# A change to a kernel

A Trainium2 kernel in raw Bass. Each change is traced through the code before it is run; then its result is given, and at the end why.

## The inputs

From the reference program:

~~~python
kernel_name = 'mk_dlrm_tower_d1_rec_r8_8ffcb0'
~~~

The reference program's inputs, by name, type and shape:

~~~text
dense_ctx: float32 [512, 16]
ids: int32 [512, 40]
tbl_0: float32 [1250, 16]
tbl_1: float32 [1250, 16]
tbl_2: float32 [125000, 16]
tbl_3: float32 [1250, 16]
tbl_4: float32 [1250, 16]
tbl_5: float32 [125000, 16]
tbl_6: float32 [12500, 16]
tbl_7: float32 [1000, 16]
tbl_8: float32 [1250, 16]
tbl_9: float32 [1250, 16]
tbl_10: float32 [1000, 16]
tbl_11: float32 [125000, 16]
tbl_12: float32 [125000, 16]
tbl_13: float32 [12500, 16]
tbl_14: float32 [12500, 16]
tbl_15: float32 [125000, 16]
tbl_16: float32 [1000, 16]
tbl_17: float32 [1250, 16]
tbl_18: float32 [12500, 16]
tbl_19: float32 [1250, 16]
tbl_20: float32 [1250, 16]
tbl_21: float32 [1000, 16]
tbl_22: float32 [1250, 16]
tbl_23: float32 [12500, 16]
tbl_24: float32 [1000, 16]
tbl_25: float32 [1250, 16]
tbl_26: float32 [125000, 16]
tbl_27: float32 [1000, 16]
tbl_28: float32 [1250, 16]
tbl_29: float32 [12500, 16]
tbl_30: float32 [125000, 16]
tbl_31: float32 [125000, 16]
tbl_32: float32 [1250, 16]
tbl_33: float32 [1250, 16]
tbl_34: float32 [1000, 16]
tbl_35: float32 [125000, 16]
tbl_36: float32 [125000, 16]
tbl_37: float32 [125000, 16]
tbl_38: float32 [125000, 16]
tbl_39: float32 [1250, 16]
W_top1: float32 [400, 512]
b_top1: float32 [512]
W_top2: float32 [512, 256]
b_top2: float32 [256]
W_top3: float32 [256, 1]
L0_rec_k0: float32 [128, 40, 40]
L0_rec_k1: float32 [128, 128, 40]
L0_rec_k2: float32 [128, 128, 40]
~~~

## The kernel

This version passes the check below. Lines that stand in the diff are not repeated here, as marked.

~~~python
import concourse.bass as bass
from concourse import mybir
from contextlib import ExitStack
B, M, D, O = 512, 40, 16, 128
P = 128
BT = B // P
GROUP = 512
GPB = P * D // GROUP
TPG = GROUP // P
SB = P // D
NTILES = B * D // P
MT = 65
MH = M + 1
KD = M // 2 + 1
# ... lines 15 to 68 stand in the diff
    AX = mybir.AxisListType
    ctx = ExitStack()
    where = {}
    with ctx:
        def sb(name, shape, dt=f32):
            t = ctx.enter_context(nc.sbuf_tensor(name, shape, dt))
            row = 4
            for n in shape[1:]:
                row *= n
            where[name] = nc.sbuf_base - -(-row // 32) * 32
            return t
        def over(home, name, shape, dt=f32, skip=0):
            return nc.alloc_sbuf_tensor_at(name, shape, dt, offset=where[home] + skip)
        def bank(name):
            return ctx.enter_context(nc.psum_tensor(name, [P, BANK], f32))
        def sem(name):
            return ctx.enter_context(nc.semaphore(name))
# ... lines 86 to 104 stand in the diff
        z0 = sb("z0", [P, B])
# ... lines 106 to 114 stand in the diff
        w3s = sb("w3s", [P, H2 // P])
# ... lines 116 to 149 stand in the diff
            "out_ready", "stored")]
        block = ctx.enter_context(nc.Block())
        def over_b_tiles(eng, body):
            with eng.Fori(0, BT - 1) as u:
# ... lines 154 to 170 stand in the diff
            sp.dma_start(w0a[:, :], k0a).then_inc(s_w0, 16)
            sp.dma_start(w0b[:, :], k0b).then_inc(s_w0, 16)
            sp.dma_start(k2s[:, :, :], k2.rearrange("h (m o) -> h m o", o=O)).then_inc(s_k2, 16)
# ... lines 174 to 186 stand in the diff
            sp.wait_ge(s_out, 16)
        @block.gpsimd
        def _(pool):
            def take_ids(t):
                nc.gpsimd.tensor_copy(idx_now[:, :], idx[:, t, :]).then_inc(s_idxnow, 1)
                pool.wait_ge(s_idxnow, t + 1)
            def gather(fields):
                for m in fields:
                    nc.gpsimd.indirect_dma_start(
                        x0g[:, m, :], None, tables[m],
                        bass.IndirectOffsetOnAxis(ap=idx_now[:, m:m + 1], axis=0)).then_inc(s_gather, 16)
            pool.wait_ge(s_idx, 16)
            take_ids(0)
            gather(range(M))
# ... lines 201 to 275 stand in the diff
            def copy_G(T):
                act.wait_ge(s_G, T + 3)
# ... lines 278 to 294 stand in the diff
                    for p in range(TPG * NCH):
                        j, c = p // NCH, p % NCH
                        tile = slot * TPG + j
                        T = u * (GPB * TPG) + tile
                        if OWNER[c] == "A":
                            if rank(c) == 1:
                                act.wait_ge(s_chain, STT * T + MB)
# ... lines 302 to 308 stand in the diff
                                ins = nc.scalar.activation(
                                    scaled[:, rank(c) - 1, i * O:(i + 1) * O],
                                    Y[(NCH * tile + c) % YB][:, i * O:(i + 1) * O], ACT.Copy,
                                    scale=xtok[slot % 2][:, j, m:m + 1])
                            ins.then_inc(s_yA, 1)
                        for step in steps_at(slot, last, p):
                            prep(step, u, slot)
                        if c == G_AT:
                            copy_G(T - 1)
            over_b_tiles(act, body)
            copy_G(NTILES - 1)
            act.wait_ge(s_z2, 1)
            nc.scalar.activation(z2[:, :], X1[:, :], ACT.Copy).then_inc(s_z2s, 1)
            act.wait_ge(s_mlp, 9 * 16)
            for i in range(H1 // P):
                act.wait_ge(s_h1, i + 1)
# ... lines 325 to 363 stand in the diff
                                            ALU.subtract).then_inc(s_x1lo, 1)
# ... lines 365 to 399 stand in the diff
                    for p in range(TPG * NCH):
                        j, c = p // NCH, p % NCH
                        tile = slot * TPG + j
# ... lines 403 to 410 stand in the diff
                                m, n = c * MB + i, (rank(c) - 1) * MB + i
# ... lines 412 to 442 stand in the diff
                    if q == 0:
# ... lines 444 to 479 stand in the diff
                    pe.wait_ge(s_x1lo, u * GPB + slot + 1)
                    if slot == 0:
                        pe.wait_ge(s_k1lo, NCH)
                    hi, lo = x1hi[slot % 2], x1lo[slot % 2]
                    for p in range(TPG * NCH):
                        j, c = p // NCH, p % NCH
                        tile = slot * TPG + j
                        T = u * (GPB * TPG) + tile
                        Tf, cf = (T, c - YB) if c >= YB else (T - 1, c - YB + NCH)
                        if OWNER[cf] == "A":
                            pe.wait_ge(s_yA, NA * (Tf + 1) + rank(cf))
                        else:
                            pe.wait_ge(s_chain, STT * (Tf + 1) + MB * rank(cf))
                        y = Y[(NCH * tile + c) % YB][:, :]
                        tok, cols = slice(j * P, (j + 1) * P), slice(c * BANK, (c + 1) * BANK)
                        nc.tensor.matmul(y, hi[:, tok], k1lo[:, cols], start=True, stop=False)
                        nc.tensor.matmul(y, hi[:, tok], k1hi[:, cols], start=False, stop=False)
                        nc.tensor.matmul(y, lo[:, tok], k1hi[:, cols], start=False, stop=True).then_inc(s_y, 1)
                        for step in steps_at(slot, last, p):
                            prep(step, u, slot)
                        if c == G_AT:
                            make_G(T - 1, (tile - 1) % 2)
            over_b_tiles(pe, body)
            make_G(NTILES - 1, (NTILES - 1) % 2)
            pe.wait_ge(s_mlp, 9 * 16)
            pe.wait_ge(s_chain, STT * (NTILES + 1))
            pe.wait_ge(s_yA, NA * (NTILES + 1))
            pe.wait_ge(s_x1free, BT * GPB)
            for i in range(H1 // P):
                o = slice(i * P, (i + 1) * P)
                nc.tensor.matmul(Y[i][:, :], w1s[0][:, o], z0[:, :], start=True, stop=False)
                nc.tensor.matmul(Y[i][:, :], w1cs[:, o], ctxs[:, :], start=False, stop=False)
            pe.wait_ge(s_k2, 16)
            pe.wait_ge(s_Gout, NTILES + 2)
            for i in range(H1 // P):
                nc.tensor.matmul(Y[i][:, :], w1s[1][:, i * P:(i + 1) * P], G[:, M, SB:], start=False, stop=False)
            for m in range(M):
                ins = nc.tensor.matmul(X1[:, :], k2s[:, m, :], G[:, m, SB:], start=(m == 0), stop=(m == M - 1))
            ins.then_inc(s_z2, 1)
            pe.wait_ge(s_z2s, 1)
            for i in range(H1 // P):
                nc.tensor.matmul(Y[i][:, :], w1s[2][:, i * P:(i + 1) * P], z2[:, :], start=False,
                                 stop=True).then_inc(s_h1, 1)
# ... lines 523 to 529 stand in the diff
            for k in range(H2 // P):
                pe.wait_ge(s_h2s, k + 1)
                ins = nc.tensor.matmul(GB[0:1, :], w3s[:, k:k + 1], h2[:, k, :], start=(k == 0),
                                       stop=(k == H2 // P - 1))
# ... lines 534 to 547 stand in the diff
    from concourse.bass_utils import run_bass_kernel_spmd
    a = {n: np.asarray(v) for n, v in inputs.items()}
    k0 = a["L0_rec_k0"].transpose(1, 2, 0)
    h = np.arange(M)
    k0a = np.zeros((KC, M, NC0, O), np.float32)
    k0b = np.zeros((KC, M, NC0, O), np.float32)
    for k in range(KD):
# ... lines 555 to 561 stand in the diff
        "k0a": k0a.reshape(PR, NC0 * O), "k0b": k0b.reshape(PR, NC0 * O),
        "k1": a["L0_rec_k1"].transpose(1, 2, 0).reshape(O, M * O),
        "k2": a["L0_rec_k2"].transpose(1, 2, 0).reshape(O, M * O),
# ... lines 565 to 579 stand in the diff
~~~

## The check

Each version is built for the chip and then run in the instruction-level simulator with its race detector on. The run must end, and the outputs must be finite and agree with the reference within bounds. A version can fail by a data race, a semaphore race, a deadlock, NaN or inf, wrong values, a read of memory that it has not written, or a refusal by the build. The simulator fills memory that was never written with NaN and refuses most reads of bytes that still belong to an earlier tile.

## Change 1, to the kernel above

~~~diff
--- before.py
+++ after.py
@@ -15,54 +15,55 @@
 KC = 3
 NC0 = KD // KC
 PR = KC * M
-LO = 64
-XR = LO + M
+ROLLS = M + KC * NC0 - 1
+NR = 4
 BANK = 512
 MB = BANK // O
 NCH = M // MB
-YB = 4
+YB = 5
 OWNER = "ADADADADAD"
 NA, ND = OWNER.count("A"), OWNER.count("D")
 STT = ND * MB
-FOLDS = NA - 1
+FOLDS = NA - 2
+MERGE = 3
 CTX = 16
 H1, H2 = 512, 256
-AT = {"a3": 8, "xtok": 11, "x1": 36}
-AT.update({f"xt{q}": 2 * q for q in range(4)})
-for c_ in range(NC0):
-    AT.update({f"roll{c_}": 10 + 7 * c_ // 2, f"ph{c_}": 10 + 7 * c_ // 2, f"pl{c_}": 12 + 7 * c_ // 2,
-               f"l0_{c_}": 14 + 7 * c_ // 2})
-GATHER_TILES = 11
-FINISH_AT, G_AT = 3, 6
+XT_SLOT = 2
+XT_AT = (28, 31, 34, 37)
+XTOK_AT, PROD_AT, PROD_APART, L0_LAG = 3, 4, 4.5, 3
+GATHER_TILES = 10
+GATHER_EARLY = 11
+MERGE_AT = (5, 7, 7)
+G_AT = 9
+def position(step):
+    if step == "xtok":
+        return XTOK_AT
+    if step == "x1":
+        return position(f"l0_{NC0 - 1}") + 1
+    if step[:2] == "xt":
+        return XT_AT[int(step[2:])]
+    kind, c = step[:-1], int(step[-1])
+    return int(PROD_AT + PROD_APART * c) + (L0_LAG if kind == "l0_" else 0)
+def prep_steps(slot, last=False):
+    if last and slot == GPB - 1:
+        return []
+    names = [f"xt{q}" for q in range(4)] * (slot in (-1, XT_SLOT) and not last)
+    names += ["xtok"] + [f"{kind}{c}" for kind in ("prod", "l0_") for c in range(NC0)] + ["x1"]
+    if slot == -1:
+        return names
+    return sorted(names, key=position)
 def rank(c):
     return OWNER[:c + 1].count(OWNER[c])
-def prep_steps(with_xt):
-    names = [f"xt{q}" for q in range(4)] * with_xt + ["a3", "xtok"]
-    for step in ("roll", "ph", "pl", "l0_"):
-        names += [f"{step}{c}" for c in range(NC0)]
-    names.append("x1")
-    return sorted(names, key=lambda n: AT[n])
-def g_odd(slot):
-    return (slot + 1) % 2
-def empties(step):
-    if step in ("a3", "xtok"):
-        return "A"
-    return "D" if step[:2] == "xt" or step[:4] == "roll" else None
 def sel_use(u, slot, step):
-    uses = [n for n in prep_steps(slot in (-1, GPB - 1)) if empties(n)]
-    i = uses.index(step)
-    g = u * GPB + slot + 1 if slot >= 0 else 0
-    xts = 4 * (u + 1) if slot >= 0 else 0
-    base = {"A": 2 * g, "D": xts + NC0 * g}
-    count = {w: base[w] + sum(empties(n) == w for n in uses[:i + 1]) for w in "AD"}
-    bank = (slot + 1 + i) % 2
-    if i >= 2:
-        w = empties(uses[i - 2])
-        former = (w, base[w] + sum(empties(n) == w for n in uses[:i - 1]))
-    else:
-        former = ("D", base["D"] - 1 + i) if slot >= 0 else None
-    return bank, xts + 9 * g + i + 1, count, former
-def build(nc, ids, tables, k0a, k0b, k1, k2, ctxT, w1, w1c, b1, w2, b2, w3, selw_in, ident_in, mask_in, out):
+    if slot < 0:
+        return 4 if step == "xtok" else int(step[2:])
+    if step == "xtok":
+        return 5 + 8 * u + slot + 4 * (slot > XT_SLOT)
+    return 5 + 8 * u + XT_SLOT + 1 + int(step[2:])
+def chunk(u, slot, c):
+    k = NC0 * (slot + 1) + c
+    return GPB * NC0 * u + k, k % NR, GPB * NC0 // NR * u + k // NR
+def build(nc, ids, tables, k0a, k0b, k1, k2, ctxT, w1, w1c, b1, w2, b2, w3, ident_in, mask_in, scratch, out):
     f32, f32r, i32 = mybir.dt.float32, mybir.dt.float32r, mybir.dt.int32
     ALU = mybir.AluOpType
     ACT = mybir.ActivationFunctionType
@@ -86,19 +87,15 @@
         idx = sb("idx", [P, BT, M], i32)
         idx_now = sb("idx_now", [P, M], i32)
         x0g = sb("x0g", [P, MT, D])
-        XT = sb("XT", [XR, P * D], f32r)
+        XT = sb("XT", [MT, P * D])
         A3 = sb("A3", [P, GROUP])
-        prod = sb("prod", [P, GROUP])
-        prodhi = [sb(f"prodhi{i}", [PR, GROUP], f32r) for i in range(2)]
-        prodlo = sb("prodlo", [PR, GROUP], f32r)
+        pairs = [sb(f"pairs{i}", [P, GROUP]) for i in range(NR)]
         x1hi = [sb(f"x1hi{i}", [P, GROUP], f32r) for i in range(2)]
         x1lo = [sb(f"x1lo{i}", [P, GROUP], f32r) for i in range(2)]
         xtok = [sb(f"xtok{i}", [P, TPG, M]) for i in range(2)]
         scaled = sb("scaled", [P, NA, BANK])
-        fold = sb("fold", [P, BANK])
-        scaled_sum = [sb(f"scaled_sum{i}", [P, O]) for i in range(2)]
-        chain = sb("chain", [P, MB, O])
-        chain_sum = sb("chain_sum", [P, O])
+        fold = [sb(f"fold{i}", [P, BANK]) for i in range(2)]
+        chain = [sb(f"chain{i}", [P, BANK]) for i in range(2)]
         x2 = [sb(f"x2_{i}", [P, O]) for i in range(2)]
         diag = [sb(f"diag{i}", [P, MH, SB]) for i in range(2)]
         G = sb("G", [P, MH, SB + B])
@@ -106,9 +103,7 @@
         k1hi = sb("k1hi", [P, M * O], f32r)
         k1lo = sb("k1lo", [P, M * O], f32r)
         k2s = sb("k2s", [P, M, O])
-        w0hi = sb("w0hi", [PR, NC0 * O], f32r)
-        w0lo = sb("w0lo", [PR, NC0 * O], f32r)
-        selw = sb("selw", [XR, (NC0 + 1) * PR], f32r)
+        w0 = sb("w0", [PR, NC0 * O])
         ident = sb("ident", [P, P])
         mask = sb("mask", [P, SB])
         credit = sb("credit", [1, 8])
@@ -116,34 +111,35 @@
         b1s = sb("b1s", [P, H1 // P])
         b2s = sb("b2s", [P, H2 // P])
         k1raw = over("G", "k1raw", [P, NCH, BANK])
-        w0a, w0b, w0 = (over("G", f"w0{n}", [PR, NC0 * O], skip=4 * (NCH * BANK + i * NC0 * O))
-                        for i, n in enumerate(("a", "b", "sum")))
-        selraw = over("G", "selraw", [XR, (NC0 + 1) * PR], skip=4 * (NCH * BANK + 3 * NC0 * O))
-        w1s = [A3, prod, fold]
+        w0a, w0b = (over("G", f"w0{n}", [PR, NC0 * O], skip=4 * (NCH * BANK + i * NC0 * O))
+                    for i, n in enumerate(("a", "b")))
+        w1s = [A3, pairs[0], pairs[1]]
         w1cs, ctxs = (over("XT", n, [CTX, H1], skip=4 * H1 * i) for i, n in enumerate(("w1cs", "ctxs")))
         z2 = over("XT", "z2", [P, B], skip=8 * H1)
         w2s = over("x0g", "w2s", [P, H1 // P, H2])
         h1 = scaled
         h2, ys = G[:, 0:2, 0:B], G[0:1, 2, 0:B]
         Y = [bank(f"Y{i}") for i in range(YB)]
-        SEL = [bank(f"SEL{i}") for i in range(2)]
+        SEL = bank("SEL")
         X1 = bank("X1")
         GB = bank("GB")
+        H = [SEL, Y[YB - 1]]
         s_idx, s_k1, s_const, s_w0, s_mlp, s_k2 = [sem(n) for n in (
             "idx_in", "k1_in", "const_in", "w0_in", "mlp_in", "k2_in")]
         s_gzero = sem("x0g_padded")
         s_gather, s_idxnow = sem("gathered"), sem("idx_ready")
-        s_k1hi, s_k1lo, s_selw, s_w0sum, s_w0hi, s_w0lo, s_xtzero, s_dzero, s_dones = [sem(n) for n in (
-            "k1hi_ready", "k1lo_ready", "selw_ready", "w0_summed", "w0hi_ready", "w0lo_ready", "xt_zeroed", "diag_zeroed", "diag_ones")]
+        s_k1hi, s_k1lo, s_w0sum, s_dzero, s_dones = [sem(n) for n in (
+            "k1hi_ready", "k1lo_ready", "w0_summed", "diag_zeroed", "diag_ones")]
         s_sel = sem("sel_filled")
-        s_selE = {"A": sem("sel_emptied_by_act"), "D": sem("sel_emptied_by_dve")}
-        s_xthi = sem("xt_high_ready")
-        s_ph, s_pl, s_l0 = sem("prod_high_ready"), sem("prod_low_ready"), sem("l0_done")
+        s_selE = sem("sel_emptied")
+        s_scratch, s_a3 = sem("scratch_written"), sem("a3_in")
+        s_roll = [sem(f"rolled_in{i}") for i in range(NR)]
+        s_prod, s_l0 = sem("products_ready"), sem("l0_done")
         s_x1hi, s_x1lo, s_x1free = sem("x1_high_ready"), sem("x1_low_ready"), sem("x1_bank_free")
         s_y, s_yA = sem("y_filled"), sem("y_emptied_by_act")
         s_chain = sem("chain_steps")
         s_fold = sem("pool_folds")
-        s_sum, s_csum, s_x2 = sem("scaled_sum_ready"), sem("chain_sum_ready"), sem("x2_ready")
+        s_merge = sem("tile_sums_merged")
         s_diag, s_G, s_Gout = sem("diag_ready"), sem("g_filled"), sem("g_copied")
         s_z2, s_z2s, s_h1, s_h1s, s_h2, s_h2s, s_yy, s_ys, s_out = [sem(n) for n in (
             "z2_filled", "z2_ready", "h1_filled", "h1_ready", "h2_filled", "h2_ready", "out_filled",
@@ -154,17 +150,12 @@
                 body(u, False)
             body(BT - 1, True)
         def steps_at(slot, last, p):
-            if last and slot == GPB - 1:
-                return []
-            return [n for n in prep_steps(slot == GPB - 1) if AT[n] == p]
-        def a3_ready(u, slot):
-            return sel_use(u, slot, "a3")[2]["A"]
-        def xtok_ready(g):
-            return 2 * (g + 1)
+            return [n for n in prep_steps(slot, last) if position(n) == p]
+        def xtok_ready(u, slot):
+            return sel_use(u, slot - 1, "xtok") + 1 if slot else 5 + 8 * u
         @block.sync
         def _(sp):
             sp.dma_start(idx[:, :, :], ids).then_inc(s_idx, 16)
-            sp.dma_start(selraw[:, :], selw_in).then_inc(s_const, 16)
             sp.dma_start(ident[:, :], ident_in).then_inc(s_const, 16)
             sp.dma_start(mask[:, :], mask_in).then_inc(s_const, 16)
             sp.dma_start(k1raw[:, :, :], k1.rearrange("h (c n) -> h c n", n=BANK)).then_inc(s_k1, 16)
@@ -174,13 +165,41 @@
             sp.dma_start(w3s[:, :], w3).then_inc(s_mlp, 16)
             sp.dma_start(b1s[:, :], b1).then_inc(s_mlp, 16)
             sp.dma_start(b2s[:, :], b2).then_inc(s_mlp, 16)
+            def write_scratch(t, transposed):
+                sp.wait_ge(s_selE, transposed)
+                for r in range(0, ROLLS, M):
+                    rows = min(M, ROLLS - r)
+                    sp.dma_start(scratch[r:r + rows, :], XT[0:rows, :]).then_inc(s_scratch, 16)
+                sp.wait_ge(s_scratch, 32 * (t + 1))
+            def read_scratch(u, slot):
+                g = u * GPB + slot + 1
+                def rows(first, step):
+                    return bass.AP(scratch.tensor, first * P * D + (slot + 1) % GPB * GROUP,
+                                   [[step * P * D, KC], [P * D, M], [1, GROUP]])
+                if slot >= 0:
+                    sp.wait_ge(s_prod, NC0 * g)
+                sp.dma_start(A3[0:PR, :], rows(0, 0)).then_inc(s_a3, 16)
+                for c in range(NC0):
+                    n, buf, _ = chunk(u, slot, c)
+                    if slot >= 0 or c >= NR:
+                        sp.wait_ge(s_l0, n - NR + 1)
+                    sp.dma_start(pairs[buf][0:PR, :], rows(KC * c, 1)).then_inc(s_roll[buf], 16)
+            write_scratch(0, 4)
+            read_scratch(0, -1)
+            def body(u, last):
+                for slot in range(GPB - last):
+                    read_scratch(u, slot)
+                    if slot == XT_SLOT and not last:
+                        sp.wait_ge(s_a3, 16 * (GPB * u + slot + 2))
+                        for buf in range(NR):
+                            sp.wait_ge(s_roll[buf], 16 * (NC0 * (u + 1)))
+                        write_scratch(u + 1, sel_use(u, slot, "xt3") + 1)
+            for u in range(BT): body(u, u==BT-1)
             sp.wait_ge(s_x1free, BT * GPB)
-            for k in range(2):
+            for k in range(3):
                 sp.dma_start(w1s[k][:, :], w1[k * P:(k + 1) * P, :]).then_inc(s_mlp, 16)
             sp.dma_start(w1cs[:, :], w1c).then_inc(s_mlp, 16)
             sp.dma_start(ctxs[:, :], ctxT).then_inc(s_mlp, 16)
-            sp.wait_ge(s_sum, NTILES + 2)
-            sp.dma_start(w1s[2][:, :], w1[2 * P:3 * P, :]).then_inc(s_mlp, 16)
             sp.dma_start(w2s[:, :, :], w2.rearrange("(c p) n -> p c n", p=P)).then_inc(s_mlp, 16)
             sp.wait_ge(s_ys, 1)
             sp.dma_start(out, ys).then_inc(s_out, 16)
@@ -201,75 +220,67 @@
             for i in range(2):
                 nc.gpsimd.memset(diag[i][:, :, :], 0.0).then_inc(s_dzero, 1)
             pool.wait_ge(s_dzero, 2)
-            pool.wait_ge(s_const, 48)
+            pool.wait_ge(s_const, 32)
             for i in range(2):
                 nc.gpsimd.tensor_copy(diag[i][:, M, :], mask[:, :]).then_inc(s_dones, 1)
             pool.wait_ge(s_dones, 2)
-            nc.gpsimd.memset(scaled_sum[1][:, :], 0.0).then_inc(s_sum, 2)
+            nc.gpsimd.memset(fold[1][:, :], 0.0).then_inc(s_fold, FOLDS)
             nc.gpsimd.memset(credit[:, 0:1], 0.0).then_inc(s_G, 1)
-            nc.gpsimd.memset(credit[:, 5:6], 0.0).then_inc(s_fold, FOLDS)
             nc.gpsimd.memset(credit[:, 1:2], 0.0).then_inc(s_diag, 1)
-            def body(u, last):
+            pool.wait_ge(s_selE, 4)
+            take_ids(1)
+            gather(range(GATHER_EARLY))
+            def body(u, gathers):
                 for tile in range(GPB * TPG):
                     slot, j = tile // TPG, tile % TPG
                     T = u * (GPB * TPG) + tile
-                    pool.wait_ge(s_selE["A"], xtok_ready(u * GPB + slot))
+                    early = tile - (XT_SLOT + 1) * TPG
+                    if gathers == 2 and early == 0:
+                        pool.wait_ge(s_selE, sel_use(u, XT_SLOT, "xt3") + 1)
+                        take_ids(u + 2)
+                    pool.wait_ge(s_selE, xtok_ready(u, slot))
                     pool.wait_ge(s_G, T + 1)
                     nc.gpsimd.tensor_tensor(
                         diag[tile % 2][:, 0:M, :],
                         xtok[slot % 2][:, j, :].unsqueeze(2).to_broadcast([P, M, SB]),
                         mask[:, :].unsqueeze(1).to_broadcast([P, M, SB]), ALU.mult).then_inc(s_diag, 1)
-                    pool.wait_ge(s_sum, T + 2)
+                    sums = fold[tile % 2]
+                    pool.wait_ge(s_merge, MERGE * T + 1)
                     for a in range(2, NA):
                         pool.wait_ge(s_yA, NA * (T + 1) + a + 1)
                         if a > 2:
                             pool.wait_ge(s_fold, FOLDS * (T + 1) + a - 2)
-                        nc.gpsimd.tensor_tensor(fold[:, :], scaled[:, 1, :] if a == 2 else fold[:, :],
+                        nc.gpsimd.tensor_tensor(sums[:, :], scaled[:, 1, :] if a == 2 else sums[:, :],
                                                 scaled[:, a, :], ALU.add).then_inc(s_fold, 1)
-                    pool.wait_ge(s_fold, FOLDS * (T + 1) + NA - 2)
-                    nc.gpsimd.tensor_tensor(fold[:, 0:2 * O], fold[:, 0:2 * O], fold[:, 2 * O:4 * O],
-                                            ALU.add).then_inc(s_fold, 1)
-                    pool.wait_ge(s_fold, FOLDS * (T + 2))
-                    pool.wait_ge(s_x2, T + 1)
-                    nc.gpsimd.tensor_tensor(scaled_sum[tile % 2][:, :], fold[:, 0:O], fold[:, O:2 * O],
-                                            ALU.add).then_inc(s_sum, 1)
-                    if not last and tile == 0:
-                        pool.wait_ge(s_xthi, 4 * (u + 1))
-                        take_ids(u + 1)
-                    if not last and 1 <= tile <= GATHER_TILES:
-                        gather(range(M * (tile - 1) // GATHER_TILES, M * tile // GATHER_TILES))
-            over_b_tiles(pool, body)
+                    if gathers and tile < GATHER_TILES:
+                        late = M - GATHER_EARLY
+                        gather(range(GATHER_EARLY + late * tile // GATHER_TILES,
+                                     GATHER_EARLY + late * (tile + 1) // GATHER_TILES))
+                    if gathers == 2 and early >= 0:
+                        gather(range(GATHER_EARLY * early // TPG, GATHER_EARLY * (early + 1) // TPG))
+            with pool.Fori(0, BT - 2) as u:
+                body(u, 2)
+            body(BT - 2, 1)
+            body(BT - 1, 0)
         @block.scalar
         def _(act):
             def prep(step, u, slot):
                 g, par = (u * GPB + slot + 1, (slot + 1) % 2) if slot >= 0 else (0, 0)
-                if empties(step):
-                    bank, filled, _, _ = sel_use(u, slot, step)
-                if step == "a3":
-                    act.wait_ge(s_sel, filled)
-                    if slot >= 0:
-                        act.wait_ge(s_selE["D"], sel_use(u, slot, step)[2]["D"])
-                    nc.scalar.activation(A3[0:PR, :], SEL[bank][0:PR, :], ACT.Copy).then_inc(s_selE["A"], 1)
-                elif step == "xtok":
-                    act.wait_ge(s_sel, filled)
+                if step == "xtok":
+                    act.wait_ge(s_sel, sel_use(u, slot, step) + 1)
                     if slot >= 0:
                         act.wait_ge(s_chain, STT * (TPG * (g - 1) + 1))
                         act.wait_ge(s_diag, TPG * (g - 1) + 1)
-                    nc.scalar.activation(xtok[par][:, :, :], SEL[bank][:, 0:TPG * PR].rearrange(
-                        "p (j r) -> p j r", r=PR)[:, :, 0:M], ACT.Copy).then_inc(s_selE["A"], 1)
+                    nc.scalar.activation(xtok[par][:, :, :], SEL[:, 0:TPG * MT].rearrange(
+                        "p (j r) -> p j r", r=MT)[:, :, 0:M], ACT.Copy).then_inc(s_selE, 1)
                 elif step[:2] == "xt":
                     q = int(step[2:])
-                    act.wait_ge(s_sel, filled)
+                    act.wait_ge(s_sel, sel_use(u, slot, step) + 1)
+                    if slot >= 0:
+                        act.wait_ge(s_scratch, 32 * (u + 1))
                     nc.scalar.activation(
-                        XT[0:M, :].rearrange("p (b d) -> p d b", d=D)[:, 4 * q:4 * q + 4, :],
-                        SEL[bank][0:M, :].rearrange("p (d b) -> p d b", b=P), ACT.Copy).then_inc(s_xthi, 1)
-                elif step[:2] == "ph":
-                    c = int(step[2:])
-                    act.wait_ge(s_selE["D"], sel_use(u, slot, f"roll{c}")[2]["D"])
-                    if slot >= 0 or c >= 2:
-                        act.wait_ge(s_l0, NC0 * g + c - 1)
-                    nc.scalar.activation(prodhi[(g_odd(slot) + c) % 2][:, :], prod[0:PR, :],
-                                         ACT.Copy).then_inc(s_ph, 1)
+                        XT[:, :].rearrange("p (b d) -> p d b", d=D)[:, 4 * q:4 * q + 4, :],
+                        SEL[0:MT, :].rearrange("p (d b) -> p d b", b=P), ACT.Copy).then_inc(s_selE, 1)
                 elif step == "x1":
                     act.wait_ge(s_l0, NC0 * (g + 1))
                     nc.scalar.activation(x1hi[par][:, :], X1[:, :], ACT.Copy).then_inc(s_x1hi, 1)
@@ -278,17 +289,13 @@
                 nc.scalar.activation(
                     G[:, :, bass.ds((T + 1) * SB, SB)],
                     GB[:, 0:MH * SB].rearrange("p (m b) -> p m b", b=SB), ACT.Copy).then_inc(s_Gout, 1)
-            act.wait_ge(s_const, 48)
-            nc.scalar.activation(selw[:, :], selraw[:, :], ACT.Copy).then_inc(s_selw, 1)
-            act.wait_ge(s_w0sum, 1)
-            nc.scalar.activation(w0hi[:, :], w0[:, :], ACT.Copy).then_inc(s_w0hi, 1)
+            act.wait_ge(s_const, 32)
             act.wait_ge(s_k1, 16)
             for c in range(NCH):
                 nc.scalar.activation(k1hi[:, c * BANK:(c + 1) * BANK], k1raw[:, c, :], ACT.Copy).then_inc(s_k1hi, 1)
             nc.scalar.activation(credit[:, 2:3], ident[0:1, 0:1], ACT.Copy).then_inc(s_yA, NA)
             nc.scalar.activation(credit[:, 3:4], ident[0:1, 0:1], ACT.Copy).then_inc(s_Gout, 1)
-            act.wait_ge(s_xtzero, 1)
-            for step in prep_steps(True):
+            for step in prep_steps(-1):
                 prep(step, 0, -1)
             def body(u, last):
                 for slot in range(GPB):
@@ -302,7 +309,7 @@
                             else:
                                 act.wait_ge(s_fold, FOLDS * T + max(rank(c) - 2, 1))
                             if rank(c) == 1:
-                                act.wait_ge(s_selE["A"], xtok_ready(u * GPB + slot))
+                                act.wait_ge(s_selE, xtok_ready(u, slot))
                             act.wait_ge(s_y, NCH * T + c + 1)
                             for i in range(MB):
                                 m = c * MB + i
@@ -325,39 +332,19 @@
                 nc.scalar.activation(h1[:, i, :], Y[i][:, :], ACT.Relu, bias=b1s[:, i:i + 1]).then_inc(s_h1s, 1)
             for i in range(H2 // P):
                 act.wait_ge(s_h2, i + 1)
-                nc.scalar.activation(h2[:, i, :], SEL[i][:, :], ACT.Relu, bias=b2s[:, i:i + 1]).then_inc(s_h2s, 1)
+                nc.scalar.activation(h2[:, i, :], H[i][:, :], ACT.Relu, bias=b2s[:, i:i + 1]).then_inc(s_h2s, 1)
             act.wait_ge(s_yy, 1)
             nc.scalar.activation(ys, GB[0:1, :], ACT.Copy).then_inc(s_ys, 1)
         @block.vector
         def _(dve):
             def prep(step, u, slot):
                 g, par = (u * GPB + slot + 1, (slot + 1) % 2) if slot >= 0 else (0, 0)
-                if empties(step):
-                    bank, filled, _, _ = sel_use(u, slot, step)
-                if step[:4] == "roll":
-                    c = int(step[4:])
-                    dve.wait_ge(s_sel, filled)
-                    dve.wait_ge(s_selE["A"], a3_ready(u, slot))
-                    if slot >= 0 or c:
-                        dve.wait_ge(s_pl, NC0 * g + c)
-                    nc.vector.tensor_tensor(prod[0:PR, :], SEL[bank][0:PR, :], A3[0:PR, :],
-                                            ALU.mult).then_inc(s_selE["D"], 1)
-                elif step[:2] == "pl":
-                    c = int(step[2:])
-                    dve.wait_ge(s_ph, NC0 * g + c + 1)
-                    if slot >= 0 or c:
-                        dve.wait_ge(s_l0, NC0 * g + c)
-                    nc.vector.tensor_tensor(
-                        prodlo[:, :], prod[0:PR, :],
-                        prodhi[(g_odd(slot) + c) % 2][:, :].bitcast(f32), ALU.subtract).then_inc(s_pl, 1)
-                elif step[:2] == "xt" and step != "xtok":
-                    q = int(step[2:])
-                    dve.wait_ge(s_xthi, (4 * (u + 1) if slot >= 0 else 0) + q + 1)
-                    nc.vector.tensor_tensor(
-                        XT[LO:XR, :].rearrange("p (b d) -> p d b", d=D)[:, 4 * q:4 * q + 4, :],
-                        SEL[bank][0:M, :].rearrange("p (d b) -> p d b", b=P),
-                        XT[0:M, :].bitcast(f32).rearrange("p (b d) -> p d b", d=D)[:, 4 * q:4 * q + 4, :],
-                        ALU.subtract).then_inc(s_selE["D"], 1)
+                if step[:4] == "prod":
+                    _, buf, fills = chunk(u, slot, int(step[4:]))
+                    dve.wait_ge(s_a3, 16 * (g + 1))
+                    dve.wait_ge(s_roll[buf], 16 * (fills + 1))
+                    nc.vector.tensor_tensor(pairs[buf][0:PR, :], pairs[buf][0:PR, :], A3[0:PR, :],
+                                            ALU.mult).then_inc(s_prod, 1)
                 elif step == "x1":
                     dve.wait_ge(s_x1hi, g + 1)
                     nc.vector.tensor_tensor(x1lo[par][:, :], X1[:, :], x1hi[par][:, :].bitcast(f32),
@@ -365,35 +352,29 @@
                     nc.vector.tensor_reduce(z0[:, bass.ds(g * (GROUP // D), GROUP // D)],
                                             X1[:, :].rearrange("p (b d) -> p b d", d=D), AX.X,
                                             ALU.add).then_inc(s_x1free, 1)
-            def merge(T):
-                dve.wait_ge(s_chain, STT * (T + 2))
-                nc.vector.tensor_tensor(chain[:, 0:2, :], chain[:, 0:2, :], chain[:, 2:4, :],
-                                        ALU.add).then_inc(s_csum, 1)
-                dve.wait_ge(s_csum, 2 * T + 3)
-                dve.wait_ge(s_x2, T + 2)
-                nc.vector.tensor_tensor(chain_sum[:, :], chain[:, 0, :], chain[:, 1, :],
-                                        ALU.add).then_inc(s_csum, 1)
-            def finish(T, buf):
-                dve.wait_ge(s_csum, 2 * T + 4)
-                dve.wait_ge(s_sum, T + 3)
-                nc.vector.tensor_tensor(x2[buf][:, :], chain_sum[:, :], scaled_sum[buf][:, :],
-                                        ALU.add).then_inc(s_x2, 1)
-            nc.vector.memset(XT[:, :].bitcast(f32), 0.0).then_inc(s_xtzero, 1)
+            def merge(T, par, k):
+                sums = chain[par]
+                if k == 0:
+                    dve.wait_ge(s_chain, STT * (T + 2))
+                    dve.wait_ge(s_fold, FOLDS * (T + 2))
+                    a, b, to = sums[:, :], fold[par][:, :], sums[:, :]
+                else:
+                    dve.wait_ge(s_merge, MERGE * (T + 2) + k)
+                    n = BANK >> k
+                    a, b = sums[:, 0:n], sums[:, n:2 * n]
+                    to = sums[:, 0:n] if k < MERGE - 1 else x2[par][:, :]
+                nc.vector.tensor_tensor(to, a, b, ALU.add).then_inc(s_merge, 1)
             nc.vector.memset(x0g[:, M:MT, :], 0.0).then_inc(s_gzero, 1)
-            nc.vector.memset(chain[:, :, :], 0.0).then_inc(s_chain, STT)
-            nc.vector.memset(chain_sum[:, :], 0.0).then_inc(s_csum, 2)
-            nc.vector.memset(credit[:, 4:5], 0.0).then_inc(s_x2, 1)
+            nc.vector.memset(chain[1][:, :], 0.0).then_inc(s_chain, STT)
+            nc.vector.memset(credit[:, 4:5], 0.0).then_inc(s_merge, MERGE)
             dve.wait_ge(s_w0, 32)
             nc.vector.tensor_tensor(w0[:, :], w0a[:, :], w0b[:, :], ALU.add).then_inc(s_w0sum, 1)
-            dve.wait_ge(s_w0hi, 1)
-            nc.vector.tensor_tensor(w0lo[:, :], w0[:, :], w0hi[:, :].bitcast(f32),
-                                    ALU.subtract).then_inc(s_w0lo, 1)
             for c in range(NCH):
                 dve.wait_ge(s_k1hi, c + 1)
                 nc.vector.tensor_tensor(k1lo[:, c * BANK:(c + 1) * BANK], k1raw[:, c, :],
                                         k1hi[:, c * BANK:(c + 1) * BANK].bitcast(f32),
                                         ALU.subtract).then_inc(s_k1lo, 1)
-            for step in prep_steps(True):
+            for step in prep_steps(-1):
                 prep(step, 0, -1)
             def body(u, last):
                 for slot in range(GPB):
@@ -403,8 +384,8 @@
                         T = u * (GPB * TPG) + tile
                         if OWNER[c] == "D":
                             if rank(c) == 1:
-                                dve.wait_ge(s_selE["A"], xtok_ready(u * GPB + slot))
-                                dve.wait_ge(s_csum, 2 * T + 2)
+                                dve.wait_ge(s_selE, xtok_ready(u, slot))
+                                dve.wait_ge(s_merge, MERGE * (T + 1))
                                 dve.wait_ge(s_yA, NA * (T + 1) + 1)
                             dve.wait_ge(s_y, NCH * T + c + 1)
                             for i in range(MB):
@@ -412,31 +393,31 @@
                                 if n >= MB:
                                     dve.wait_ge(s_chain, STT * (T + 1) + n - MB + 1)
                                 nc.vector.scalar_tensor_tensor(
-                                    out=chain[:, i, :], in0=Y[(NCH * tile + c) % YB][:, i * O:(i + 1) * O],
+                                    out=chain[tile % 2][:, i * O:(i + 1) * O], in0=Y[(NCH * tile + c) % YB][:, i * O:(i + 1) * O],
                                     scalar=xtok[slot % 2][:, j, m:m + 1],
-                                    in1=chain[:, i, :] if n >= MB else scaled[:, 0, i * O:(i + 1) * O],
+                                    in1=chain[tile % 2][:, i * O:(i + 1) * O] if n >= MB else scaled[:, 0, i * O:(i + 1) * O],
                                     op0=ALU.mult, op1=ALU.add).then_inc(s_chain, 1)
-                        if c == NCH - 1:
-                            merge(T)
                         for step in steps_at(slot, last, p):
                             prep(step, u, slot)
-                        if c == FINISH_AT:
-                            finish(T - 1, (tile - 1) % 2)
+                        for k in range(MERGE):
+                            if c == MERGE_AT[k]:
+                                merge(T - 1, (tile - 1) % 2, k)
             over_b_tiles(dve, body)
-            finish(NTILES - 1, (NTILES - 1) % 2)
+            for k in range(MERGE):
+                merge(NTILES - 1, (NTILES - 1) % 2, k)
         @block.tensor
         def _(pe):
             def prep(step, u, slot):
                 g = u * GPB + slot + 1 if slot >= 0 else 0
-                if empties(step):
-                    bank, _, _, former = sel_use(u, slot, step)
-                    if former:
-                        pe.wait_ge(s_selE[former[0]], former[1])
+                if step[:2] == "xt":
+                    n = sel_use(u, slot, step)
+                    if slot >= 0 or n:
+                        pe.wait_ge(s_selE, n)
                 if step == "xtok":
-                    pe.wait_ge(s_selE["A"], a3_ready(u, slot))
                     for j in range(TPG):
-                        ins = nc.tensor.transpose(SEL[bank][:, j * PR:(j + 1) * PR], A3[0:PR, j * P:(j + 1) * P],
-                                                  ident[0:PR, 0:PR])
+                        col = (slot + 1) % GPB * GROUP + j * P
+                        ins = nc.tensor.transpose(SEL[:, j * MT:(j + 1) * MT], XT[:, col:col + P],
+                                                  ident[0:MT, 0:MT])
                     ins.then_inc(s_sel, 1)
                 elif step[:2] == "xt":
                     q, t = int(step[2:]), (u + 1 if slot >= 0 else 0)
@@ -444,36 +425,26 @@
                         pe.wait_ge(s_gzero, 1)
                         pe.wait_ge(s_gather, 16 * M * (t + 1))
                     for i in range(4):
-                        ins = nc.tensor.transpose(SEL[bank][0:MT, i * P:(i + 1) * P], x0g[:, :, 4 * q + i],
+                        ins = nc.tensor.transpose(SEL[0:MT, i * P:(i + 1) * P], x0g[:, :, 4 * q + i],
                                                   ident[:, :])
                     ins.then_inc(s_sel, 1)
-                elif empties(step):
-                    c = NC0 if step == "a3" else int(step[4:])
-                    if step == "a3" and slot in (-1, GPB - 1):
-                        pe.wait_ge(s_selE["D"], sel_use(u, slot, "xt3")[2]["D"])
-                    cols = (slot + 1) % GPB * GROUP
-                    nc.tensor.matmul(SEL[bank][0:PR, :], selw[:, c * PR:(c + 1) * PR], XT[:, cols:cols + GROUP],
-                                     start=True, stop=True).then_inc(s_sel, 1)
                 elif step[:3] == "l0_":
                     c = int(step[3:])
+                    n, buf, _ = chunk(u, slot, c)
                     if c == 0 and slot >= 0:
                         pe.wait_ge(s_x1free, g)
-                    pe.wait_ge(s_pl, NC0 * g + c + 1)
-                    w, hi, lo = slice(c * O, (c + 1) * O), prodhi[(g_odd(slot) + c) % 2], prodlo
-                    nc.tensor.matmul(X1[:, :], w0hi[:, w], lo[:, :], start=(c == 0), stop=False)
-                    nc.tensor.matmul(X1[:, :], w0hi[:, w], hi[:, :], start=False, stop=False)
-                    nc.tensor.matmul(X1[:, :], w0lo[:, w], hi[:, :], start=False,
-                                     stop=(c == NC0 - 1)).then_inc(s_l0, 1)
+                    pe.wait_ge(s_prod, n + 1)
+                    nc.tensor.matmul(X1[:, :], w0[:, c * O:(c + 1) * O], pairs[buf][0:PR, :],
+                                     start=(c == 0), stop=(c == NC0 - 1)).then_inc(s_l0, 1)
             def make_G(T, buf):
-                pe.wait_ge(s_x2, T + 3)
+                pe.wait_ge(s_merge, MERGE * (T + 3))
                 pe.wait_ge(s_diag, T + 2)
                 pe.wait_ge(s_Gout, T + 2)
                 nc.tensor.matmul(GB[:, 0:MH * SB], x2[buf][:, :], diag[buf][:, :, :].rearrange(
                     "p m b -> p (m b)"), start=True, stop=True).then_inc(s_G, 1)
-            pe.wait_ge(s_const, 48)
-            pe.wait_ge(s_selw, 1)
-            pe.wait_ge(s_w0lo, 1)
-            for step in prep_steps(True):
+            pe.wait_ge(s_const, 32)
+            pe.wait_ge(s_w0sum, 1)
+            for step in prep_steps(-1):
                 prep(step, 0, -1)
             def body(u, last):
                 for slot in range(GPB):
@@ -523,7 +494,7 @@
             for k in range(H1 // P):
                 pe.wait_ge(s_h1s, k + 1)
                 for i in range(H2 // P):
-                    ins = nc.tensor.matmul(SEL[i][:, :], w2s[:, k, i * P:(i + 1) * P], h1[:, k, :],
+                    ins = nc.tensor.matmul(H[i][:, :], w2s[:, k, i * P:(i + 1) * P], h1[:, k, :],
                                            start=(k == 0), stop=(k == H1 // P - 1))
                     if k == H1 // P - 1:
                         ins.then_inc(s_h2, 1)
@@ -534,14 +505,8 @@
             ins.then_inc(s_yy, 1)
 def constants():
     import numpy as np
-    sel = np.zeros((XR, NC0 + 1, PR), np.float32)
-    for c in range(NC0 + 1):
-        for kk in range(KC):
-            for h in range(M):
-                m = (h + (KC * c + kk if c < NC0 else 0)) % M
-                sel[m, c, kk * M + h] = sel[LO + m, c, kk * M + h] = 1.0
     mask = (np.arange(P)[:, None] // D == np.arange(SB)[None, :]).astype(np.float32)
-    return sel.reshape(XR, -1), np.eye(P, dtype=np.float32), mask
+    return np.eye(P, dtype=np.float32), mask
 def kernel(**inputs):
     import numpy as np
     import concourse.bacc as bacc
@@ -555,7 +520,7 @@
         k0a[k % KC, :, k // KC] = k0[h, (h + k) % M]
         if 0 < k < KD - 1:
             k0b[k % KC, :, k // KC] = k0[(h + k) % M, h]
-    sel, ident, mask = constants()
+    ident, mask = constants()
     arrays = {
         "ids": a["ids"].reshape(BT, P, M).transpose(1, 0, 2),
         **{f"tbl_{m}": a[f"tbl_{m}"] for m in range(M)},
@@ -565,15 +530,16 @@
         "ctxT": a["dense_ctx"].T,
         "w1": a["W_top1"][:3 * P], "w1c": a["W_top1"][3 * P:], "b1": a["b_top1"].reshape(-1, P).T,
         "w2": a["W_top2"], "b2": a["b_top2"].reshape(-1, P).T, "w3": a["W_top3"].reshape(-1, P).T,
-        "selw": sel, "ident": ident, "mask": mask,
+        "ident": ident, "mask": mask,
     }
     arrays = {n: np.ascontiguousarray(v) for n, v in arrays.items()}
     nc = bacc.Bacc("TRN2", target_bir_lowering=False, num_devices=1)
     ap = {n: nc.dram_tensor("in_" + n, v.shape, mybir.dt.from_np(v.dtype), kind="ExternalInput").ap()
           for n, v in arrays.items()}
     out = nc.dram_tensor("out", (1, B), mybir.dt.float32, kind="ExternalOutput").ap()
+    scratch = nc.dram_tensor("scratch", (ROLLS, P * D), mybir.dt.float32, kind="Internal").ap()
     build(nc, ap["ids"], [ap[f"tbl_{m}"] for m in range(M)], ap["k0a"], ap["k0b"], ap["k1"], ap["k2"],
-          ap["ctxT"], ap["w1"], ap["w1c"], ap["b1"], ap["w2"], ap["b2"], ap["w3"], ap["selw"],
-          ap["ident"], ap["mask"], out)
+          ap["ctxT"], ap["w1"], ap["w1c"], ap["b1"], ap["w2"], ap["b2"], ap["w3"], ap["ident"],
+          ap["mask"], scratch, out)
     r = run_bass_kernel_spmd(nc, [{"in_" + n: v for n, v in arrays.items()}], core_ids=[0])
     return r.results[0]["out"].reshape(B, 1)
~~~

### Trace

1. The hunks, in order.
   - Constants: YB 4→5, FOLDS=NA-2=3, MERGE=3, NR=4, ROLLS=40+21-1=60, plus new `position`, `sel_use` and `chunk`.
   - Buffers: XT becomes f32 [65,2048]; four `pairs`; two `fold` and two `chain`; one w0; `selw`, the product splits and the separate sums go.
   - Overlays and banks: w1s takes A3, pairs[0] and pairs[1]; one SEL bank; H=[SEL,Y4].
   - Semaphores: one s_selE; new s_scratch, s_a3, s_roll, s_prod, s_merge.
   - SP: scratch writes and rolled reads.
   - Pool: three folds and earlier gathers. ACT: XT copies. DVE: in-place products and a three-step merge. PE: transposes of XT and plain fp32 l0.
   - Host: a DRAM scratch [60,2048], no selw.

2. Space. Y0..Y4, SEL, X1 and GB make 8 banks. In SBUF, `pairs` (8 KiB) replaces prod, prodhi and prodlo (8 KiB). Fold and chain grow by 4 KiB; the removed sums, selw and one w0 copy exceed that. No growth.

3. Count of SEL uses. Prologue: xt0..3 are 0..3, xtok is 4. For u=0, slots 0, 1, 2 have xtok 5, 6, 7; slot 2 then has xt0..3 = 8..11 (positions 28..37, after xtok at 3); slot 3 has 12. u=1 starts at 13 = 5+8. The last u=3 uses 29, 30, 31 with no xt and nothing in slot 3. PE waits s_selE≥n and ACT waits s_sel≥n+1, so the bank alternates strictly.

4. Is XT overwritten while still read? ACT in slot 2 waits `s_scratch, 32 * (u + 1)`; ROLLS=60 gives two DMAs (40 and 20 rows), 32 per write, so both have landed. The xtok transpose of columns 1536..2047 is use 7, already emptied before use 8. In slot 3 xtok waits s_selE≥12, after xt3. All 65 rows are written, the padding coming from the x0g memset under s_gzero. Closed.

5. Scratch ranges and reuse. Chunk 6 starts at row 18; the last row is 18+2+39=59, inside 60. Row r holds field r mod 40, which matches k0a. Before write u+1, SP waits s_a3≥16(4u+4): loads from slots -1, 0, 1, 2 make 4 at u=0. It also waits each s_roll≥112(u+1), and 28 chunks over 4 buffers make 7 each. Then it waits s_scratch≥32(t+1) before reading. The Trainium skill's DMA page says only the full count shows that data landed; every wait here is a full total.

6. Pairs. Chunk n refills buffer n%4 after `s_l0, n - NR + 1`, so l0 of n-4 is complete, as is its product. For n=7 (slot 0, c=0): buffer 3, fills 1, wait s_roll[3]≥32, with chunk 3 the first fill. For n=28 (slot 3, c=0): buffer 0, fills 7. At u=1, slot -1 does not occur and slot 0 gives n=35, fills 8, buffer 3: chunks 3,7,..,31 are eight earlier fills. One DMA per semaphore is outstanding. A3 reloads after s_prod≥7g, all seven products of the previous group.

7. Can the roll pipeline deadlock? Products lie at 4,8,13,17,22,26,31 and l0 at 7,11,16,20,25,29,34. Product 4 at 22 needs l0_0 at 7. In the prologue DVE runs prod0..6 while PE runs l0 on its own queue, so prod4 receives its load. After slot 2, SP waits for xt3 at 37, before the next prod0 at 4 of slot 3. No cycle.

8. Fold counts. Credit 3 and ops a=2,3,4 give 3(T+1)+a-1. ACT waits 3T+max(rank-2,1): ranks 2 and 3 need op a=2 of T-1 (3T+1), rank 4 needs 3T+2, rank 5 needs 3T+3. Each matches its last reader. Pool writes fold[T%2] after s_merge≥3T+1: merge(T-2,k=0) brings exactly that. T=1 needs 4, the merge of the memset fold[1].

9. Merge. Credit is 3; merge(-1) reads zeroed chain[1] and fold[1] and ends at 6, which make_G(-1) awaits with `MERGE * (T + 3)`. Widths are 512, 256+256, then 128+128 into x2. At tile T, DVE waits 3(T+1), so merge(T-2) has freed chain[T%2]. The dependent steps wait 3(T+2)+k. T=63 ends at 3·66=198, what the last make_G waits for.

10. Is x2 overwritten while make_G reads it? merge(T) k=2 writes x2[T%2] in tile T+1 at c=7; its former reader make_G(T-2) is in tile T-1 at c=9. DVE has already waited for later s_y increments from PE. The Trainium skill's TensorE page says matmuls complete in program order, so that covers the read.

11. G timing. PE make_G(T-1) at c=9 needs merge(T-1) at DVE c=7, which needs Y chunks up to 7 and the folds of T-1. ACT copy_G at c=9 follows. PE chunk c waits for c-5; bank (10·tile+c)%5=c%5 agrees. ACT xtok at p=3 waits for chain and diag of tile 4s-1, neither of which needs ACT at p=3. No cycle.

12. Gathers. ids(1) and fields 0..10 start after s_selE≥4, when all x0g transposes and old gathers are done. Tiles 0..9 gather 11..39. For u=0 and 1, tile 12 waits 12+8u and loads u+2; tiles 12..15 fetch 0..10. u=2 finishes table 3. PE waits 640(t+1) in total before xt0 at tile 10. idx_now changes only after those completions.

13. X1 and the tail. l0_0 waits s_x1free≥g; ACT then DVE read X1 serially. After s_x1free≥16, A3, pairs, XT and x0g have no readers, so the weight DMAs may land. s_mlp still totals 3+3+2+1=9. Y4 last held c=9, and PE waits for full s_chain and s_yA before H uses it; SEL's last ACT read precedes those s_yA increments. k1raw and w0a are consumed before copy_G(-1), through s_w0sum and s_k1lo.

14. Operand forms. w0 and pairs are both f32 on 120 partitions, output 512 columns. The xtok transposes are f32 [65,128] with ident[0:65,0:65]. DVE inputs start at partition 0. The rolled source is [3,40,512] against [120,512]: equal counts, and the partition side is one dim on SBUF with multi-dim steps only in DRAM. Whether the builder wants equal shapes is not settled; the Trainium skill does not say.

15. Weighing: every count closes. The riskiest new access is the rewrite of scratch under the rolled reads, closed by `sp.wait_ge(s_roll[buf], 16 * (NC0 * (u + 1)))` and the s_a3 wait. The residual doubt is the shape of the DMA source. The forecast is a pass.

Verdict before the run: it passes the check (chance of passing: 80 in 100).

### Result

The version passed the check.

## Why change 1 passed

A near version deadlocked:

~~~text
DeadlockException: Deadlock detected!
simulate(): machine quiescent with 14 timeline(s) still parked — deadlock:
  Core 0: PL waits for ACT, ACT waits for PE, PE waits for PL.
  The program has branches, so an instruction said to be still to come may never run.
  Core 0: PL is stuck at I-920 (TensorTensor, kernel.py:253): y_emptied_by_act (Sem128) is 57 and must be >= 58. ACT I-1662 (Activation, kernel.py:316) adds 1 on each pass of its loop, and ACT is stuck in that loop at I-8601; 159 more instructions would add to it.
[cut]
~~~

From that version to this one:

~~~diff
--- before.py
+++ after.py
@@ -30,7 +30,7 @@
 H1, H2 = 512, 256
 XT_SLOT = 2
-XT_AT = (23, 26, 29, 32)
+XT_AT = (28, 31, 34, 37)
 XTOK_AT, PROD_AT, PROD_APART, L0_LAG = 3, 4, 4.5, 3
-GATHER_TILES = 11
+GATHER_TILES = 10
 GATHER_EARLY = 11
 MERGE_AT = (5, 7, 7)
~~~

The easiest place to break was the loop between Pool's gathers and the Y pipeline. PE's xt0 waits on `pe.wait_ge(s_gather, 16 * M * (t + 1))`, while Pool issues each share of gathers after that tile's folds, which themselves need PE and ACT.

In the near version `GATHER_TILES = 11` put the last share behind the folds of tile 10. `XT_AT` began at 23, which is tile 10, c=3. The message's 58 is `NA * (T + 1) + a + 1` with T=10, a=2: Pool needs ACT's rank-3 result, chunk 4. The count 57 covers ranks 1 and 2, chunks 0 and 2. PE sits at the gather wait after chunk 3, so chunk 4 never comes. The message prints that PE waits for PL. That this is the gather wait follows from the code, since the line naming PE's instruction is cut: it is the only wait on Pool that PE meets between chunks 3 and 4.

Here `GATHER_TILES = 10` puts the last share in tile 9, whose folds need ACT chunks only to c=8 of tile 9. `XT_AT = (28, 31, 34, 37)` moves the wait to tile 10, c=8, after PE has issued chunks 4 and 8. By the code, either line alone breaks this particular cycle; neither alone was run. The rule comes from the code: an in-order stream must not wait for work queued behind something that needs its own later instructions.

On a chip. No chip run of this version is shown, and a pass in the simulator leaves that open.

The trace in hindsight. The forecast was right. The recount agrees on the SEL uses, 28 chunks per table, 112 per roll semaphore, fold and merge counts, 198, and nine `s_mlp` loads.

The cause is only partly covered. Step 12 places the last late gathers in tile 9 and the PE wait in tile 10, which are the deciding facts, but checks only totals and the reuse of x0g and `idx_now`. It does not ask whether Pool can reach those gathers while PE waits. Steps 7 and 11 test the roll and G loops for cycles without this one. Step 15 names the scratch rewrite as the main risk; its waits do close it.

The result settles step 14's doubt: the builder accepted the [3,40,512] DMA source against 120 SBUF rows.

To carry over. When gathers are spread over the tiles of a pipelined kernel, find the tile and chunk where the consumer waits for their total, and check that the work queued ahead of the last gather needs nothing the consumer issues after that wait.
